# Linear-attention output projection moved to split float32r matmuls, with the weights and gated activations split on chip and the buffers re-laid

A Trainium2 kernel in raw Bass, reviewed for correctness before it was run.

## The reference

~~~python
import numpy as np
import jax
import jax.numpy as jnp
def _softmax(x, axis=-1):
    return jax.nn.softmax(x, axis=axis)
def _gelu(x):
    return jax.nn.gelu(x, approximate=True)
def _silu(x):
    return jax.nn.silu(x)
def _sigmoid(x):
    return jax.nn.sigmoid(x)
def _layernorm(x, axis=-1, eps=1e-05):
    m = jnp.mean(x, axis=axis, keepdims=True)
    v = jnp.var(x, axis=axis, keepdims=True)
    return (x - m) / jnp.sqrt(v + eps)
def _scatter_add(tgt, idx, src, axis=0):
    return tgt.at[idx].add(src)
def _segment_sum(src, seg, n):
    return jax.ops.segment_sum(src, seg, n)
kernel_name = 'mk_perceiver_d1_seqx_r4_82156e'
def setup_inputs(seed: int=0):
    np.random.seed(seed)
    _w = jnp.asarray
    def _rec_inputs():
        import jax
        import jax.numpy as jnp
        _rk = jax.random.key(seed)
        x = 0.0002417 + 0.9998 * jax.random.normal(jax.random.fold_in(_rk, 1), (64, 32, 256), jnp.float32)
        _lenS = 32 - jax.random.randint(jax.random.fold_in(_rk, 7), (64,), 0, max(1, 32 // 4) + 1, jnp.int32)
        _lenS2 = 257 - jax.random.randint(jax.random.fold_in(_rk, 8), (64,), 0, max(1, 257 // 4) + 1, jnp.int32)
        _ctx_1024P = jax.random.normal(jax.random.fold_in(_rk, 11), (64, 16, 256), jnp.float32)
        _ctx_1024c = jax.random.dirichlet(jax.random.fold_in(_rk, 511), 0.3 * jnp.ones((16,), jnp.float32), (64, 257))
        _ctx_1024t = jnp.einsum('bsk,bkd->bsd', _ctx_1024c, _ctx_1024P)
        _ctx_1024t = _ctx_1024t * jax.lax.rsqrt(jnp.mean(jnp.square(_ctx_1024t)) + 1e-12) * 0.953939
        ctx_1024 = 7.22013e-05 + 1.00017 * (_ctx_1024t + 0.3 * jax.random.normal(jax.random.fold_in(_rk, 611), (64, 257, 256), jnp.float32))
        return (x, ctx_1024)
    x, ctx_1024 = _rec_inputs()
    def _L0_xattn_setup():
        import jax, jax.numpy as jnp
        import numpy as np
        D_MODEL = 256
        B, S = (4, 512)
        key = jax.random.key(seed)
        ks = jax.random.split(key, 10)
        s = 1.0 / np.sqrt(D_MODEL)
        return {'k': jax.random.normal(ks[0], (B, S, D_MODEL), jnp.float32), 'v': jax.random.normal(ks[1], (B, S, D_MODEL), jnp.float32), 'q': jax.random.normal(ks[2], (B, S, D_MODEL), jnp.float32), 'Wk': jax.random.normal(ks[3], (D_MODEL, D_MODEL), jnp.float32) * s, 'Wv': jax.random.normal(ks[4], (D_MODEL, D_MODEL), jnp.float32) * s, 'bv': jnp.zeros((D_MODEL,), jnp.float32), 'Wq': jax.random.normal(ks[5], (D_MODEL, D_MODEL), jnp.float32) * s, 'bq': jnp.zeros((D_MODEL,), jnp.float32), 'Wo': jax.random.normal(ks[6], (D_MODEL, D_MODEL), jnp.float32) * s, 'bo': jnp.zeros((D_MODEL,), jnp.float32)}
    _L0_xattn_all = _L0_xattn_setup()
    _L0_xattn_in = {k: v for k, v in _L0_xattn_all.items() if k in ('Wk', 'Wv', 'bv', 'Wq', 'bq', 'Wo', 'bo')}
    del _L0_xattn_all
    def _L0_attn_setup():
        import jax, jax.numpy as jnp
        import numpy as np
        B, T, DIM = (2, 256, 256)
        H, D = (16, 64)
        key = jax.random.key(seed)
        k1, k2, k3, k4 = jax.random.split(key, 4)
        s = DIM ** (-0.5)
        return {'x': jax.random.normal(k1, (B, T, DIM), jnp.float32), 'w_qkv': jax.random.normal(k2, (DIM, 3 * H * D), jnp.float32) * s, 'w_gate': jax.random.normal(k3, (DIM, H * D), jnp.float32) * s, 'w_out': jax.random.normal(k4, (H * D, DIM), jnp.float32) * s}
    _L0_attn_all = _L0_attn_setup()
    _L0_attn_in = {k: v for k, v in _L0_attn_all.items() if k in ('w_qkv', 'w_gate', 'w_out')}
    del _L0_attn_all
    def _L0_ffn_setup():
        import jax, jax.numpy as jnp
        import numpy as np
        NUM_EXPERTS = 8
        TOP_K = 2
        DIM = 256
        HIDDEN = 1024
        B, S = (2, 256)
        key = jax.random.key(seed)
        k_x, k_g, k_1, k_2, k_3 = jax.random.split(key, 5)
        s_d = 1.0 / np.sqrt(DIM)
        s_h = 1.0 / np.sqrt(HIDDEN)
        return {'x': jax.random.normal(k_x, (B, S, DIM), dtype=jnp.float32), 'gate_w': jax.random.normal(k_g, (NUM_EXPERTS, DIM), dtype=jnp.float32) * s_d, 'w1': jax.random.normal(k_1, (NUM_EXPERTS, HIDDEN, DIM), dtype=jnp.float32) * s_d, 'w2': jax.random.normal(k_2, (NUM_EXPERTS, DIM, HIDDEN), dtype=jnp.float32) * s_h, 'w3': jax.random.normal(k_3, (NUM_EXPERTS, HIDDEN, DIM), dtype=jnp.float32) * s_d}
    _L0_ffn_all = _L0_ffn_setup()
    _L0_ffn_in = {k: v for k, v in _L0_ffn_all.items() if k in ('gate_w', 'w1', 'w2', 'w3')}
    del _L0_ffn_all
    return {'x': x, 'ctx_1024': ctx_1024, 'L0_xattn_Wk': _L0_xattn_in['Wk'], 'L0_xattn_Wv': _L0_xattn_in['Wv'], 'L0_xattn_bv': _L0_xattn_in['bv'], 'L0_xattn_Wq': _L0_xattn_in['Wq'], 'L0_xattn_bq': _L0_xattn_in['bq'], 'L0_xattn_Wo': _L0_xattn_in['Wo'], 'L0_xattn_bo': _L0_xattn_in['bo'], 'L0_attn_w_qkv': _L0_attn_in['w_qkv'], 'L0_attn_w_gate': _L0_attn_in['w_gate'], 'L0_attn_w_out': _L0_attn_in['w_out'], 'L0_ffn_gate_w': _L0_ffn_in['gate_w'], 'L0_ffn_w1': _L0_ffn_in['w1'], 'L0_ffn_w2': _L0_ffn_in['w2'], 'L0_ffn_w3': _L0_ffn_in['w3']}
def reference(x, ctx_1024, L0_xattn_Wk, L0_xattn_Wv, L0_xattn_bv, L0_xattn_Wq, L0_xattn_bq, L0_xattn_Wo, L0_xattn_bo, L0_attn_w_qkv, L0_attn_w_gate, L0_attn_w_out, L0_ffn_gate_w, L0_ffn_w1, L0_ffn_w2, L0_ffn_w3):
    import jax
    import jax.numpy as jnp
    def _L0_xattn_ref(k, v, q, Wk, Wv, bv, Wq, bq, Wo, bo):
        import jax, jax.numpy as jnp
        import numpy as np
        D_MODEL = 256
        B, S = (4, 512)
        kp = jnp.einsum('bsd,ed->bse', k, Wk)
        vp = jnp.einsum('bsd,ed->bse', v, Wv) + bv
        qp = jnp.einsum('bsd,ed->bse', q, Wq) + bq
        scale = 1.0 / jnp.sqrt(jnp.float32(kp.shape[-1]))
        scores = jnp.einsum('bqd,bkd->bqk', qp, kp) * scale
        probs = jax.nn.softmax(scores, axis=-1)
        ctx = jnp.einsum('bqk,bkd->bqd', probs, vp)
        return jnp.einsum('bqd,ed->bqe', ctx, Wo) + bo
    def _L0_attn_ref(x, w_qkv, w_gate, w_out):
        import jax, jax.numpy as jnp
        import numpy as np
        B, T, DIM = (2, 256, 256)
        H, D = (16, 64)
        b, t, c = x.shape
        qkv = (x @ w_qkv).reshape(b, t, 3, H, D)
        q, k, v = (qkv[:, :, 0], qkv[:, :, 1], qkv[:, :, 2])
        gate = jax.nn.sigmoid((x @ w_gate).reshape(b, t, H, D))
        q = jax.nn.elu(q) + 1.0
        k = jax.nn.elu(k) + 1.0
        k_cum = jnp.cumsum(k, axis=1)
        kv = jnp.cumsum(k[..., None, :] * v[..., :, None], axis=1)
        numerator = jnp.einsum('bthj,bthij->bthi', q, kv)
        denominator = jnp.einsum('bthj,bthj->bth', q, k_cum)
        out = numerator / (denominator[..., None] + 1e-06)
        out = out * gate
        return out.reshape(b, t, H * D) @ w_out
    def _L0_ffn_ref(x, gate_w, w1, w2, w3):
        import jax, jax.numpy as jnp
        import numpy as np
        NUM_EXPERTS = 8
        TOP_K = 2
        DIM = 256
        HIDDEN = 1024
        B, S = (2, 256)
        orig_shape = x.shape
        xt = x.reshape(-1, orig_shape[-1])
        scores = xt @ gate_w.T
        top_vals, top_idx = jax.lax.top_k(scores, TOP_K)
        top_w = jax.nn.softmax(top_vals, axis=-1)
        combine = jnp.einsum('tke,tk->te', jax.nn.one_hot(top_idx, NUM_EXPERTS, dtype=xt.dtype), top_w)
        h = jax.nn.silu(jnp.einsum('td,ehd->eth', xt, w1)) * jnp.einsum('td,ehd->eth', xt, w3)
        ye = jnp.einsum('eth,edh->etd', h, w2)
        y = jnp.einsum('te,etd->td', combine, ye)
        return y.reshape(orig_shape)
    x = x + _L0_xattn_ref(ctx_1024, ctx_1024, _layernorm(x, axis=-1), L0_xattn_Wk, L0_xattn_Wv, L0_xattn_bv, L0_xattn_Wq, L0_xattn_bq, L0_xattn_Wo, L0_xattn_bo)
    x = x + _L0_attn_ref(_layernorm(x, axis=-1), L0_attn_w_qkv, L0_attn_w_gate, L0_attn_w_out)
    x = x + _L0_ffn_ref(_layernorm(x, axis=-1), L0_ffn_gate_w, L0_ffn_w1, L0_ffn_w2, L0_ffn_w3)
    return x
_drawn_inputs = setup_inputs
def setup_inputs(seed=0):
    import zlib
    import numpy as np
    out = dict(_drawn_inputs(seed))
    spreads = {'L0_xattn_bv': (0.0, 0.1), 'L0_xattn_bq': (0.0, 0.1), 'L0_xattn_bo': (0.0, 0.1)}
    factors = {}
    for name, (base, spread) in spreads.items():
        noise = np.random.default_rng([zlib.crc32(name.encode()), seed]).standard_normal(out[name].shape)
        drawn = base * np.exp(spread * noise) if base else spread * noise
        out[name] = jnp.asarray(drawn.astype(out[name].dtype))
    for name, factor in factors.items():
        out[name] = (out[name] * factor).astype(out[name].dtype)
    return out
~~~

## The kernel before

This version passed the check below.

Parts that the change does not touch are left out, as marked.

~~~python
from contextlib import ExitStack
import numpy as np
import concourse.bass as bass
from concourse import mybir
F32 = mybir.dt.float32
F32R = mybir.dt.float32r
I32 = mybir.dt.int32
U32 = mybir.dt.uint32
ALU = mybir.AluOpType
ACT = mybir.ActivationFunctionType
AX = mybir.AxisListType
P = 128
B, T, D = 64, 32, 256
S = 257
DC = D // P
BT = P // T
NT = B // BT
KC = S // P
H, HD = 16, 64
HF = H * HD
FC = HF // P
E, HID = 8, 1024
HC = HID // P
TOP = 2
SLOT_TILES = (TOP * NT * P + E * (P - 1)) // P
SLOTS = SLOT_TILES * P
MAXT = NT
LN_EPS = 1e-5
DEN_EPS = 1e-6
C_ID = 0
C_MASK = C_ID + P
C_TWOS = C_MASK + T
C_LOW = C_TWOS + P
C_ONES = C_LOW + P
C_BATCH = C_ONES + P
C_IOTA = C_BATCH + BT
C_STEP = C_IOTA + E
C_TILE = C_STEP + MAXT
# ... lines 39 to 42 left out
C_END = C_EPS2 + 1
def constants():
# ... lines 45 to 50 left out
    c[:, C_ONES:C_ONES + P] = 1.0
    c[:, C_BATCH:C_BATCH + BT] = p[:, None] // T == np.arange(BT)[None, :]
    c[:, C_IOTA:C_IOTA + E] = np.arange(E)
    c[:, C_STEP:C_STEP + MAXT] = P * np.arange(MAXT)
# ... lines 55 to 59 left out
    return c
def wait(eng, sem, value):
    if isinstance(value, int) and value <= 0:
        return
    eng.wait_ge(sem, value)
def skewed(eng, step, first, lo, hi, last):
    for t in range(first, lo):
# ... lines 67 to 77 left out
def build(nc, ctx, a, out):
    BASE = 16512
    TOP_ADDR = 229344
    EXP_BYTES = 2 * DC * HID * 4
    W13_AT = TOP_ADDR - E * EXP_BYTES
    EARLY = 2
    LATE_AT = W13_AT + EARLY * EXP_BYTES
    slab = ctx.enter_context(nc.sbuf_tensor("slab", [P, (TOP_ADDR - BASE) // 4], F32))
    at = {"low": BASE, "late": LATE_AT}
    def place(name, shape, dtype=F32, where="low"):
        n = 4
        for d in shape[1:]:
            n *= d
        t = nc.alloc_sbuf_tensor_at(name, shape, dtype, offset=at[where])
        at[where] += (n + 31) // 32 * 32
        return t
    con = place("con", [P, C_END])
    bn6 = [place(f"bn6_{i}", [P, NT, 6]) for i in range(3)]
    mean = [place(f"mean{i}", [P, NT]) for i in range(3)]
    rstd = [place(f"rstd{i}", [P, NT]) for i in range(3)]
    half = place("half", [P, NT])
    sq = place("sq", [P, NT])
    eps = place("eps", [P, 1])
    tile_e = place("tile_e", [P, SLOT_TILES], I32)
    slot_row = place("slot_row", [P, SLOT_TILES], I32)
    slot_w = place("slot_w", [P, SLOT_TILES])
    experts_at = at["low"]
    x_all = place("x_all", [P, NT, D])
    gw = place("gw", [P, DC, E])
    w_out = place("w_out", [P, FC, D])
    shared = at["low"]
    w13 = nc.alloc_sbuf_tensor_at("w13", [P, E, 2, DC, HID], F32, offset=W13_AT)
    ident = con[:, C_ID:C_ID + P]
    ones = con[:, C_ONES:C_ONES + P]
    wa_hi = nc.alloc_sbuf_tensor_at("wa_hi", [P, DC, 4 * HF], F32R, offset=TOP_ADDR - 2 * DC * 4 * HF * 4)
    wa_lo = nc.alloc_sbuf_tensor_at("wa_lo", [P, DC, 4 * HF], F32R, offset=TOP_ADDR - DC * 4 * HF * 4)
    SW = 512
    NPIECE = DC * 4 * HF // SW
    assert NPIECE == NT
    wq = place("wq", [P, DC, D], where="late")
    wk = place("wk", [P, DC, D], where="late")
    wv = place("wv", [P, DC, D], where="late")
    wo = place("wo", [P, DC, D], where="late")
    stage = place("stage", [P, 2, SW], where="late")
    ctx_n = place("ctx_n", [P, 2, BT, KC, D], where="late")
    ctx_t = place("ctx_t", [P, 2, BT, DC, S])
    ctx_l = place("ctx_l", [BT, 2, D])
    bqc = place("bqc", [P, DC])
    bvc = place("bvc", [P, DC])
    bor = place("bor", [1, D])
    bvb = place("bvb", [P, DC, P])
    m_qk = place("m_qk", [P, DC, D])
    c_qk = place("c_qk", [P, DC])
    w_vo = place("w_vo", [P, DC, D])
    bias = place("bias", [P, D])
    xn = place("xn", [P, 2, D])
    xnT = place("xnT", [P, 2, DC, P])
    qkT = place("qkT", [P, 2, DC, P])
    mx = place("mx", [P, 2, 1])
    nmx = place("nmx", [P, 2, 1])
    rs = place("rs", [P, 2, 1])
    rrs = place("rrs", [P, 2, 1])
    prob = place("prob", [P, 2, S + 3])
    p_last = place("p_last", [P, 2, BT])
    pT = place("pT", [P, 2, KC, P])
    pTl = place("pTl", [BT, 2, P])
    cn = place("cn", [P, D])
    cT = place("cT", [P, DC, P])
    zero = place("zero", [P, D])
    assert at["low"] <= W13_AT and at["late"] <= TOP_ADDR - 2 * DC * 4 * HF * 4, (at, W13_AT)
    at["low"], at["late"] = shared, LATE_AT
    att = place("att", [P, 2, FC, 2, T], where="late")
    den = place("den", [P, 2, FC * 2 * T], where="late")
    neg = place("neg", [P, 2, 512], where="late")
    ex = place("ex", [P, 2, 512], where="late")
    xn2 = place("xn2", [P, 2, D], where="late")
    assert at["late"] <= TOP_ADDR - 2 * DC * 4 * HF * 4
    qT = place("qT", [P, FC, 2 * P])
    kT = place("kT", [P, FC, 2 * P])
    xT_hi = place("xT_hi", [P, DC, 2 * P], F32R)
    xT_lo = place("xT_lo", [P, DC, 2 * P], F32R)
    v_sb = place("v_sb", [P, 2, HF])
    goT = place("goT", [P, 2, FC, 2 * P])
    assert at["low"] <= W13_AT, (at, W13_AT)
    PC = 1024
    at["low"] = experts_at + 10 * PC * 4
    at["late"] = LATE_AT
    xn3 = place("xn3", [P, NT, D], where="late")
    assert at["late"] <= LATE_AT + EXP_BYTES
    xT3 = place("xT3", [P, 2, DC, P])
    IN_SLOTS = 4
    sc = place("sc", [P, NT, E])
    m8 = place("m8", [P, NT, 8])
    i8 = place("i8", [P, NT, 8], U32)
    i8f = place("i8f", [P, NT, 8])
    first = place("first", [P, NT, E])
    second = place("second", [P, NT, E])
    both = place("both", [P, NT, E])
    scan = [place(f"scan{i}", [P, NT + 8, E]) for i in range(2)]
    cmp = place("cmp", [P, E, MAXT])
    tiles = [place(f"tiles{i}", [P, 4 + E]) for i in range(2)]
    slot = place("slot", [P, NT, E])
    prod = place("prod", [P, NT, E])
    posf = place("posf", [P, TOP * NT])
    pos = place("pos", [P, TOP * NT], I32)
    pos_tile = place("pos_tile", [P, TOP * NT], I32)
    pos_in = place("pos_in", [P, TOP * NT], I32)
# ... lines 185 to 194 left out
    spare = place("spare", [P, SLOT_TILES])
    assert at["low"] <= W13_AT, (at, W13_AT)
    at["low"] = experts_at
    w_hi = place("w_hi", [P, 6, PC], F32R)
    w_lo = place("w_lo", [P, 6, PC], F32R)
# ... lines 200 to 206 left out
    y_sb = place("y_sb", [P, D])
    assert at["low"] <= W13_AT, (at, W13_AT)
    ps = ctx.enter_context(nc.psum_tensor("ps", [P, 8, 512], F32))
    xn_d = nc.dram_tensor("xn_d", ((NT + 1) * P, D), F32, kind="Internal").ap()
    def sem(name):
        return ctx.enter_context(nc.semaphore(name))
    l_con, l_wx, l_wo, l_z = (sem(n) for n in ("l_con", "l_wx", "l_wo", "l_z"))
    XQ = 4
    l_x = [sem(f"l_x{q}") for q in range(XQ)]
    l_stage = [sem("l_stage0"), sem("l_stage1")]
    l_ctxT = [sem("l_ctxT0"), sem("l_ctxT1")]
    l_ctxN = [sem("l_ctxN0"), sem("l_ctxN1")]
    l_w13 = sem("l_w13")
    s_st, s_var, s_part, s_sqrt, s_rstd, s_bvb, s_mm, s_ev, s_zero, s_split_hi, s_split_lo = (
        sem(n) for n in ("s_st", "s_var", "s_part", "s_sqrt", "s_rstd", "s_bvb", "s_mm", "s_ev", "s_zero", "s_split_hi", "s_split_lo"))
    (x_ln, x_tr, x_xnT, x_qk, x_qkT, x_sc, x_max, x_nmax, x_exp, x_plast, x_pt, x_pT, x_pv, x_norm, x_ct, x_cT,
     x_out, x_bias, x_x1, x_bn) = (sem("x_" + n) for n in (
         "ln", "tr", "xnT", "qk", "qkT", "sc", "max", "nmax", "exp", "plast", "pt", "pT", "pv", "norm", "ct", "cT",
         "out", "bias", "x1", "bn"))
    (a_ln, a_tr, a_hi, a_lo, a_qk, a_neg, a_e, a_qku, a_gt, a_gtu, a_v, a_vu, a_sc, a_att, a_den, a_de, a_rec, a_norm,
     a_num, a_o, a_y, a_x2, a_bn) = (sem("a_" + n) for n in (
         "ln", "tr", "hi", "lo", "qk", "neg", "e", "qk_used", "gate", "gate_used", "v", "v_used", "sc", "att", "den",
         "de", "rec", "norm", "num", "o", "y", "x2", "bn"))
    g_ln, g_tr, g_xT, g_mm, g_sc, g_max, g_idx, r_step, r_d, r_e1, r_sum, r_in, r_tab, r_map, r_done = (
        sem(n) for n in ("g_ln", "g_tr", "g_xT", "g_mm", "g_sc", "g_max", "g_idx", "r_step", "r_d", "r_e1",
                         "r_sum", "r_in", "r_tab", "r_map", "r_done"))
    g_keep = sem("g_keep")
    o_init = sem("o_init")
    (f_xs, f_xtr, f_xh, f_xl, f_up, f_dn, f_uhi, f_ulo, f_dhi, f_dlo, f_silu, f_h, f_t, f_hh, f_hl, f_y,
     f_st) = (sem("f_" + n) for n in (
         "xs", "xtr", "xh", "xl", "up", "dn", "uhi", "ulo", "dhi", "dlo", "silu", "h", "t", "hh", "hl",
         "y", "st"))
    f_w2 = [sem("f_w2a"), sem("f_w2b")]
    block = ctx.enter_context(nc.Block())
    X_LO, X_HI = 4, 12
    @block.sync
    def _(sp):
        for buf, name in ((wq, "Wq"), (wk, "Wk"), (wv, "Wv"), (wo, "WoT")):
            sp.dma_start(buf[:, :, :], a[name].rearrange("(c p) n -> p c n", p=P)).then_inc(l_wx, 16)
        for buf, name in ((bqc, "bq"), (bvc, "bv"), (bor, "bo")):
            sp.dma_start(buf[:, :], a[name]).then_inc(l_wx, 16)
        sp.dma_start(con[:, :], a["con"]).then_inc(l_con, 16)
        for q in range(XQ):
            n = NT // XQ
            sp.dma_start(x_all[:, q * n:(q + 1) * n, :], a["x"][:, q * n:(q + 1) * n, :]).then_inc(l_x[q], 16)
        def load(t, p):
            if not valid(t, NT):
# ... lines 254 to 257 left out
            sp.dma_start(ctx_n[:, p, :, :, :].rearrange("p b c d -> p (b c d)"), a["ctxN"][t, :, :]).then_inc(l_ctxN[p], 16)
            sp.dma_start(ctx_l[:, p, :], a["ctxL"][t, :, :]).then_inc(l_ctxN[p], 16)
            wait(sp, s_split_lo, t - 1)
            sp.dma_start(stage[:, p, :], a["w_a"][:, bass.ds(t * SW, SW)]).then_inc(l_stage[p], 16)
        for t in range(2):
            load(t, t)
        sp.dma_start(w_out[:, :, :], a["w_out"].rearrange("(c p) n -> p c n", p=P)).then_inc(l_wo, 16)
        sp.dma_start(gw[:, :, :], a["gate"].rearrange("(c p) n -> p c n", p=P)).then_inc(l_wo, 16)
        for t in range(2, X_LO):
            load(t, t % 2)
        with sp.Fori(0, (X_HI - X_LO) // 2) as i:
            for u in range(2):
                load(X_LO + 2 * i + u, u)
        for t in range(X_HI, NT):
            load(t, t % 2)
        def load_expert(e):
            sp.dma_start(w13[:, e, :, :, :].rearrange("p w c h -> p (w c h)"), a["w13"][e, :, :]).then_inc(l_w13, 16)
        for e in range(EARLY):
            load_expert(e)
        sp.wait_ge(a_v, 4 * NT // 2)
        for e in range(E // 2, E):
            load_expert(e)
        sp.wait_ge(a_num, NT // 2)
        sp.wait_ge(a_o, BT * NT // 2)
        for e in range(EARLY + 1, E // 2):
            load_expert(e)
        sp.wait_ge(a_x2, NT // 2)
        sp.dma_start(out[0:NT * P, :].rearrange("(t p) d -> p t d", p=P), x_all[:, :, :]).then_inc(o_init, 16)
        for q in range(XQ):
            sp.wait_ge(g_ln, (q + 1) * NT // XQ)
            ts = slice(q * NT // XQ, (q + 1) * NT // XQ)
            sp.dma_start(xn_d[ts.start * P:ts.stop * P, :].rearrange("(t p) d -> p t d", p=P), xn3[:, ts, :]).then_inc(g_keep, 16)
        sp.wait_ge(g_keep, 16 * XQ)
        sp.wait_ge(g_tr, NT)
        load_expert(EARLY)
        def load_w2(t):
            e = sp.value_load(tile_e[0:1, bass.ds(t, 1)], min_val=0, max_val=E - 1)
            for c in range(2):
                wait(sp, f_dlo, 2 * (t - 1) + c + 1)
                sp.dma_start(w2_sb[:, c * HC // 2:(c + 1) * HC // 2, :].rearrange("p c d -> p (c d)"),
                             a["w2"][bass.ds(e, 1), :, c * HC // 2 * D:(c + 1) * HC // 2 * D].rearrange("e p n -> (e p) n")).then_inc(f_w2[c], 16)
        sp.wait_ge(r_done, 1)
        load_w2(0)
        with sp.Fori(1, SLOT_TILES) as t:
            load_w2(t)
        sp.wait_ge(f_st, 16 * SLOT_TILES)
    @block.gpsimd
    def _(pool):
# ... lines 306 to 312 left out
        with pool.Fori(0, NT // 2) as i:
            for p in range(2):
# ... lines 315 to 321 left out
                pool.tensor_tensor(lo_all[:, bass.ds(t * SW, SW)], stage[:, p, :],
                                   hi_all[:, bass.ds(t * SW, SW)].bitcast(F32), ALU.subtract).then_inc(s_split_lo, 1)
        def gather(t):
            if not valid(t, SLOT_TILES):
# ... lines 326 to 345 left out
    def _(pe):
        def mm3(dst, l_hi, l_lo, r_hi, r_lo, first, last):
            pe.matmul(dst, l_hi, r_hi, start=first, stop=False)
            pe.matmul(dst, l_hi, r_lo, start=False, stop=False)
# ... lines 350 to 390 left out
        def scores(t, p):
# ... lines 392 to 396 left out
            for dc in range(DC):
                for b in range(BT):
                    m = pe.matmul(ps[b * T:(b + 1) * T, p, 0:S], qkT[:, p, dc, b * T:(b + 1) * T], ctx_t[:, p, b, dc, :],
                                  start=dc == 0, stop=dc == DC - 1, tile_position=(0, b * T))
            m.then_inc(x_sc, 1)
        def p_tr(t, p):
# ... lines 403 to 406 left out
            for kc in range(KC):
                pe.transpose(ps[:, 4, kc * P:(kc + 1) * P], prob[:, p, kc * P:(kc + 1) * P], ident)
            pe.transpose(ps[0:BT, 4, KC * P:(KC + 1) * P], p_last[:, p, :], ident).then_inc(x_pt, 1)
        def pv(t, p):
            if not valid(t, NT):
# ... lines 412 to 416 left out
            for kc in range(KC):
                for b in range(BT):
                    m = pe.matmul(ps[b * T:(b + 1) * T, 5, 0:D], pT[:, p, kc, b * T:(b + 1) * T], ctx_n[:, p, b, kc, :],
                                  start=False, stop=kc == KC - 1, tile_position=(0, b * T), skip_group_check=True)
# ... lines 421 to 446 left out
        NR = NT // 2
        def a_trs(r):
            if not valid(r, NR):
                return
            wait(pe, a_ln, 2 * r + 2)
            wait(pe, a_o, 4 * r - 4)
            for dc in range(DC):
                for s in range(2):
                    m = pe.transpose(ps[:, 7, dc * 2 * P + s * P:dc * 2 * P + (s + 1) * P],
                                     xn2[:, s, dc * P:(dc + 1) * P], ident)
            m.then_inc(a_tr, 1)
        def across(bank, f):
            for half in range(2):
                cols = slice(f + half * P, f + (half + 1) * P)
                for dc in range(DC):
                    m = mm3(ps[:, bank, half * 2 * P:(half + 1) * 2 * P], wa_hi[:, dc, cols], wa_lo[:, dc, cols],
                            xT_hi[:, dc, :], xT_lo[:, dc, :], dc == 0, dc == DC - 1)
            return m
# ... lines 465 to 475 left out
        def a_values(r):
            for n in range(4):
# ... lines 478 to 480 left out
                for dc in range(DC):
                    m = mm3(ps[:, n, :], xT_hi[:, dc, s * P:(s + 1) * P], xT_lo[:, dc, s * P:(s + 1) * P],
                            wa_hi[:, dc, f:f + 512], wa_lo[:, dc, f:f + 512], dc == 0, dc == DC - 1)
                m.then_inc(a_v, 1)
        def a_scores(r):
            wait(pe, a_qku, 8 * r + 8)
            wait(pe, a_o, 4 * r)
            for s in range(2):
                for c in range(FC):
                    for b in range(BT):
                        tok = slice(s * P + b * T, s * P + (b + 1) * T)
                        for h in range(2):
                            rows = slice(h * HD, (h + 1) * HD)
                            m = pe.matmul(ps[b * T:(b + 1) * T, 4 + h, (s * FC + c) * T:(s * FC + c + 1) * T],
                                          kT[rows, c, tok], qT[rows, c, tok], start=True, stop=True,
                                          tile_position=(h * HD, b * T))
            m.then_inc(a_sc, 1)
        def a_dens(r):
            wait(pe, a_att, 2 * r + 2)
            for s in range(2):
                pe.matmul(ps[:, 4 + s, :], con[:, C_TWOS:C_TWOS + P], att[:, s, :, :, :].rearrange("p c h t -> p (c h t)"),
                          start=True, stop=True).then_inc(a_den, 1)
        def a_nums(r):
            wait(pe, a_norm, 2 * r + 2)
            wait(pe, a_x2, r)
            wait(pe, a_vu, 4 * r + 4)
            for s in range(2):
                for c in range(FC):
                    for h in range(2):
                        for b in range(BT):
                            rows = slice(b * T, (b + 1) * T)
                            m = pe.matmul(ps[h * HD:(h + 1) * HD, 4 + b, (2 * c + s) * T:(2 * c + s + 1) * T],
                                          v_sb[rows, s, (2 * c + h) * HD:(2 * c + h + 1) * HD], att[rows, s, c, h, :],
                                          start=True, stop=True, tile_position=(b * T, h * HD))
            m.then_inc(a_num, 1)
        def a_proj(r, u):
            wait(pe, a_o, 4 * r + 4)
            for s in range(2):
                for c in range(FC):
                    m = pe.matmul(ps[:, 6, s * D:(s + 1) * D], goT[:, u, c, s * P:(s + 1) * P], w_out[:, c, :],
                                  start=c == 0, stop=c == FC - 1)
            m.then_inc(a_y, 1)
        def astep(r, u):
            now, before = valid(r, NR), valid(r - 1, NR)
            if now:
                wait(pe, a_lo, r + 1)
                a_qks(r, range(0, 2))
            if before:
                a_dens(r - 1)
            if now:
                a_qks(r, range(2, 8))
                a_gates(r)
            if before:
                a_nums(r - 1)
            if now:
                a_values(r)
            a_trs(r + 1)
            if before:
                a_proj(r - 1, 1 - u)
            if now:
                a_scores(r)
        a_trs(0)
        pe.wait_ge(s_split_lo, NPIECE)
        pe.wait_ge(l_wo, 32)
        for r in range(NR + 1):
            astep(r, r % 2)
# ... lines 547 to 580 left out
        def up(t):
# ... lines 582 to 584 left out
            for c in range(4):
                wait(pe, f_silu if c % 2 == 0 else f_h, 2 * t - 1 + c // 2)
                wait(pe, f_ulo, 4 * t + c + 1)
                for dc in range(DC):
                    cols = slice(dc * 512, (dc + 1) * 512)
                    m = mm3(ps[:, c, :], xh[:, dc, :], xl[:, dc, :], w_hi[:, c, cols], w_lo[:, c, cols],
                            dc == 0, dc == DC - 1)
                m.then_inc(f_up, 1)
        def down(t):
# ... lines 594 to 597 left out
            for c in range(HC):
                half_ = c // (HC // 2)
                if c % (HC // 2) == 0:
                    wait(pe, f_dlo, 2 * t + half_ + 1)
                cols = slice(c % (HC // 2) * D, (c % (HC // 2) + 1) * D)
                m = mm3(ps[:, 7, 0:D], hh[:, c, :], hl[:, c, :], w_hi[:, 4 + half_, cols], w_lo[:, 4 + half_, cols],
                        c == 0, c == HC - 1)
                if c % (HC // 2) == HC // 2 - 1:
# ... lines 606 to 627 left out
    def _(act):
        act.wait_ge(s_mm, 1)
        act.activation(m_qk[:, :, :], ps[:, 0, :].rearrange("p (c d) -> p c d", c=DC), ACT.Copy).then_inc(s_ev, 1)
        act.wait_ge(s_mm, 2)
        act.activation(c_qk[:, :], ps[:, 1, 0:DC], ACT.Copy).then_inc(s_ev, 1)
        act.wait_ge(s_mm, 3)
        act.activation(w_vo[:, :, :], ps[:, 2, :].rearrange("p (c d) -> p c d", c=DC), ACT.Copy).then_inc(s_ev, 1)
        act.wait_ge(s_mm, 4)
        act.activation(bias[:, :], ps[:, 3, 0:D], ACT.Copy).then_inc(s_ev, 3)
        def deviation(n):
            act.wait_ge(s_var, n + 1)
            act.activation(rstd[n][:, :], rstd[n][:, :], ACT.Sqrt, bias=eps[:, 0:1]).then_inc(s_sqrt, 1)
        deviation(0)
        def xT_ev(t, p):
# ... lines 642 to 644 left out
            wait(act, x_qk, t - 1)
            act.activation(xnT[:, p, :, :], ps[:, 2, 0:D].rearrange("p (c d) -> p c d", c=DC), ACT.Copy).then_inc(x_xnT, 1)
        def qk_ev(t, p):
            if not valid(t, NT):
# ... lines 649 to 661 left out
        def pT_ev(t, p):
# ... lines 663 to 665 left out
            wait(act, x_pv, t - 1)
            act.activation(pT[:, p, :, :], ps[:, 4, 0:KC * P].rearrange("p (c d) -> p c d", c=KC), ACT.Copy)
            act.activation(pTl[:, p, :], ps[0:BT, 4, KC * P:(KC + 1) * P], ACT.Copy).then_inc(x_pT, 1)
        def cT_ev(t, p):
            if not valid(t, NT):
                return
            wait(act, x_ct, t + 1)
            wait(act, x_out, t)
            act.activation(cT[:, :, :], ps[:, 6, 0:D].rearrange("p (c d) -> p c d", c=DC), ACT.Copy).then_inc(x_cT, 1)
        def xstep(t, p):
            xT_ev(t + 2, p)
            exp(t, p)
            qk_ev(t + 1, 1 - p)
            pT_ev(t, p)
            cT_ev(t - 1, 1 - p)
        skewed(act, xstep, -2, X_LO, X_HI, NT + 1)
        deviation(1)
        NR = NT // 2
        def a_hi_ev(r):
            if not valid(r, NR):
                return
            wait(act, a_tr, r + 1)
            wait(act, a_v, 4 * r)
            act.activation(xT_hi[:, :, :], ps[:, 7, :].rearrange("p (c d) -> p c d", c=DC), ACT.Copy).then_inc(a_hi, 1)
        def elu_parts(r, ns):
            for n in ns:
                wait(act, a_qk, 8 * r + n + 1)
                wait(act, a_e, 8 * r + n - 1)
                act.activation(neg[:, n % 2, :], ps[:, n % 4, :], ACT.Relu, scale=-1.0).then_inc(a_neg, 1)
                wait(act, a_neg, 8 * r + n + 1)
                wait(act, a_qku, 8 * r + n - 1)
                act.activation(ex[:, n % 2, :], neg[:, n % 2, :], ACT.Exp, scale=-1.0).then_inc(a_e, 1)
        def den_ev(r):
            for s in range(2):
                wait(act, a_den, 2 * r + s + 1)
                act.activation(den[:, s, :], ps[:, 4 + s, :], ACT.Identity, bias=con[:, C_EPS2:C_EPS2 + 1]).then_inc(a_de, 1)
        def astep(r, u):
            now, before = valid(r, NR), valid(r - 1, NR)
            if now:
                elu_parts(r, range(0, 2))
            if before:
                den_ev(r - 1)
            if now:
                elu_parts(r, range(2, 8))
                for n in range(4):
                    wait(act, a_gt, 4 * r + n + 1)
                    wait(act, a_y, r - 1)
                    act.activation(goT[:, u, 2 * n:2 * n + 2, :].rearrange("p c n -> p (c n)"), ps[:, n, :], ACT.Tanh,
                                   scale=0.5).then_inc(a_gtu, 1)
                for n in range(4):
                    s, j = n // 2, n % 2
                    wait(act, a_v, 4 * r + n + 1)
                    wait(act, a_num, r)
                    act.activation(v_sb[:, s, j * 512:(j + 1) * 512], ps[:, n, :], ACT.Copy).then_inc(a_vu, 1)
            a_hi_ev(r + 1)
        a_hi_ev(0)
        for r in range(NR + 1):
            astep(r, r % 2)
        deviation(2)
        def gstep(t, p):
            wait(act, g_tr, t + 1)
            wait(act, g_mm, t - 1)
            act.activation(xT3[:, p, :, :], ps[:, p, 0:D].rearrange("p (c d) -> p c d", c=DC), ACT.Copy).then_inc(g_xT, 1)
        skewed(act, gstep, 0, 4, NT, NT)
        act.wait_ge(r_d, 1)
        act.activation(e1[:, :], dv[:, :], ACT.Exp).then_inc(r_e1, 1)
        def up_hi(t, cs, e):
            if not valid(t, SLOT_TILES):
                return
            for c in cs:
                wait(act, f_up, 4 * (t - 1) + c + 1)
                act.activation(w_hi[:, c, :].rearrange("p (c n) -> p c n", c=DC),
                               w13[:, bass.ds(e, 1), c % 2, :, c // 2 * 512:(c // 2 + 1) * 512].rearrange("p a c n -> p (a c) n"),
                               ACT.Copy).then_inc(f_uhi, 1)
        def down_hi(t):
            if not valid(t, SLOT_TILES):
                return
            for c in range(2):
                wait(act, f_w2[c], 16 * (t + 1))
                wait(act, f_dn, 2 * (t - 1) + c + 1)
                src = w2_sb[:, c * HC // 2:(c + 1) * HC // 2, :].rearrange("p c d -> p (c d)")
                act.activation(w_hi[:, 4 + c, :], src, ACT.Copy).then_inc(f_dhi, 1)
        def silu(t, j):
            if not valid(t, SLOT_TILES):
# ... lines 750 to 753 left out
        def x_hi(t):
# ... lines 755 to 757 left out
            wait(act, f_up, 4 * t)
            act.activation(xh[:, :, :], ps[:, 6, 0:D].rearrange("p (c d) -> p c d", c=DC), ACT.Copy).then_inc(f_xh, 1)
        def y_ev(t):
            if not valid(t, SLOT_TILES):
# ... lines 762 to 765 left out
        def h_hi(t):
            if not valid(t, SLOT_TILES):
                return
            wait(act, f_t, t + 1)
            act.activation(hh[:, :, :], ps[:, 4:6, :].rearrange("p a (c d) -> p (a c) d", c=4), ACT.Copy).then_inc(f_hh, 1)
        def expert(t):
            return act.value_load(tile_e[0:1, bass.ds(t, 1)], min_val=0, max_val=E - 1) if valid(t, SLOT_TILES) else None
# ... lines 773 to 795 left out
    def _(dve):
# ... lines 797 to 800 left out
        def variance(n, done):
            even, odd = (lambda k: bn6[n][:, :, k]), (lambda k: bn6[n][:, :, 3 + k])
            dve.wait_ge(done, NT)
            dve.tensor_tensor(mean[n][:, :], even(1), odd(1), ALU.add).then_inc(s_part, 1)
            dve.tensor_tensor(half[:, :], even(1), odd(1), ALU.subtract).then_inc(s_part, 1)
            dve.tensor_tensor(rstd[n][:, :], even(2), odd(2), ALU.add).then_inc(s_part, 1)
            dve.wait_ge(s_part, 7 * n + 3)
# ... lines 808 to 817 left out
        def normed(dst, t, n, done):
            dve.tensor_scalar(dst, row(t), mean[n][:, bass.ds(t, 1)], rstd[n][:, bass.ds(t, 1)],
                              ALU.subtract, ALU.mult).then_inc(done, 1)
        dve.memset(eps[:, :], LN_EPS)
        for q in range(XQ):
# ... lines 823 to 842 left out
        def last_row(t, p):
# ... lines 844 to 846 left out
            dve.reciprocal(rrs[:, p, :], rs[:, p, :])
            dve.tensor_scalar(p_last[:, p, :], con[:, C_BATCH:C_BATCH + BT], prob[:, p, S - 1:S], None,
                              ALU.mult).then_inc(x_plast, 1)
        def norm(t, p):
# ... lines 851 to 874 left out
        NR = NT // 2
        def a_lns(r):
# ... lines 877 to 879 left out
            for s in range(2):
                normed(xn2[:, s, :], 2 * r + s, 1, a_ln)
        def a_lo_ev(r):
            if not valid(r, NR):
                return
            wait(dve, a_hi, r + 1)
            dve.tensor_tensor(xT_lo[:, :, :], ps[:, 7, :].rearrange("p (c d) -> p c d", c=DC), xT_hi[:, :, :].bitcast(F32),
                              ALU.subtract).then_inc(a_lo, 1)
        def masks(r):
            mask = con[:, C_MASK:C_MASK + T].rearrange("p (a b t) -> p a b t", a=1, b=1).to_broadcast([P, 2, FC, T])
            wait(dve, a_sc, r + 1)
            for h in range(2):
                dve.tensor_tensor(att[:, :, :, h, :], ps[:, 4 + h, :].rearrange("p (s c t) -> p s c t", s=2, c=FC), mask,
                                  ALU.mult).then_inc(a_att, 1)
        def elu(r, n):
            if not valid(r, NR):
                return
            wait(dve, a_e, 8 * r + n + 1)
            wait(dve, a_sc, r)
            dst = kT if n % 2 else qT
            dve.scalar_tensor_tensor(dst[:, n // 2 * 2:n // 2 * 2 + 2, :].rearrange("p c n -> p (c n)"), ps[:, n % 4, :], 0.0,
                                     ex[:, n % 2, :], ALU.max, ALU.add).then_inc(a_qku, 1)
        def recip(r, k):
            if not valid(r, NR):
                return
            s, half_ = k // 2, slice(k % 2 * 256, (k % 2 + 1) * 256)
            wait(dve, a_de, 2 * r + s + 1)
            dve.reciprocal(den[:, s, half_], den[:, s, half_]).then_inc(a_rec, 1)
        def norm_att(r):
            for s in range(2):
                wait(dve, a_rec, 4 * r + 2 * s + 2)
                a = att[:, s, :, :, :].rearrange("p c h t -> p (c h t)")
                dve.tensor_tensor(a, a, den[:, s, :], ALU.mult).then_inc(a_norm, 1)
        def gated(r, u):
            wait(dve, a_num, r + 1)
            for b in range(BT):
                g = goT[:, u, :, :].rearrange("p c (s b t) -> p (c s) b t", s=2, b=BT)[:, :, b, :]
                num = ps[:, 4 + b, :].rearrange("p (n t) -> p n t", t=T)
                dve.scalar_tensor_tensor(g, g, 1.0, num, ALU.add, ALU.mult).then_inc(a_o, 1)
        def x2(r):
            rows = x_all[:, bass.ds(2 * r, 2), :].rearrange("p a d -> p (a d)")
            wait(dve, a_y, r + 1)
            dve.tensor_tensor(rows, ps[:, 6, :], rows, ALU.add).then_inc(a_x2, 1)
        def astep(r, u):
            before = valid(r - 1, NR)
            if before:
                masks(r - 1)
            elu(r, 0)
            elu(r, 1)
            recip(r - 1, 0)
            elu(r, 2)
            recip(r - 1, 1)
            elu(r, 3)
            elu(r, 4)
            recip(r - 1, 2)
            elu(r, 5)
            elu(r, 6)
            recip(r - 1, 3)
            elu(r, 7)
            if before:
                norm_att(r - 1)
            a_lns(r + 1)
            if before:
                gated(r - 1, 1 - u)
            a_lo_ev(r + 1)
            if before:
                x2(r - 1)
                wait(dve, a_x2, r)
                for s in range(2):
                    stats_of(2 * (r - 1) + s, 2, a_bn)
        dve.wait_ge(s_split_lo, NPIECE)
        dve.wait_ge(l_z, 32)
        a_lns(0)
        a_lo_ev(0)
        for r in range(NR + 1):
            astep(r, r % 2)
        def up_lo(t, cs, e):
            if not valid(t, SLOT_TILES):
                return
            for c in cs:
                wait(dve, f_uhi, 4 * t + c + 1)
                dve.tensor_tensor(w_lo[:, c, :].rearrange("p (c n) -> p c n", c=DC),
                                  w13[:, bass.ds(e, 1), c % 2, :, c // 2 * 512:(c // 2 + 1) * 512].rearrange("p a c n -> p (a c) n"),
                                  w_hi[:, c, :].bitcast(F32).rearrange("p (c n) -> p c n", c=DC), ALU.subtract).then_inc(f_ulo, 1)
        def expert(t):
            return dve.value_load(tile_e[0:1, bass.ds(t, 1)], min_val=0, max_val=E - 1) if valid(t, SLOT_TILES) else None
        variance(2, a_bn)
        def g_lns(t, p):
            if not valid(t, NT):
# ... lines 969 to 987 left out
        def link(m):
            steps[0] += 1
            m.then_inc(r_step, 1)
            dve.wait_ge(r_step, steps[0])
        dve.tensor_tensor(dv[:, :], m8[:, :, 1], m8[:, :, 0], ALU.subtract).then_inc(r_d, 1)
        link(dve.tensor_copy(i8f[:, :, :], i8[:, :, :]))
        iota = con[:, C_IOTA:C_IOTA + E].rearrange("p (a e) -> p a e", a=1).to_broadcast([P, NT, E])
# ... lines 995 to 1044 left out
        for k in range(TOP):
            half_ = slice(k * NT, (k + 1) * NT)
            dve.tensor_tensor(what[:, half_, 0, :], in_tile[:, half_, :],
                              con[:, C_ID1:C_ID1 + NT].rearrange("p (t a) -> p t a", a=1).to_broadcast([P, NT, SLOT_TILES]),
# ... lines 1049 to 1061 left out
        def down_lo(t):
            if not valid(t, SLOT_TILES):
                return
            for c in range(2):
                wait(dve, f_dhi, 2 * t + c + 1)
                src = w2_sb[:, c * HC // 2:(c + 1) * HC // 2, :].rearrange("p c d -> p (c d)")
                dve.tensor_tensor(w_lo[:, 4 + c, :], src, w_hi[:, 4 + c, :].bitcast(F32), ALU.subtract).then_inc(f_dlo, 1)
        def times(t, j):
            if not valid(t, SLOT_TILES):
                return
            wait(dve, f_up, 4 * t + 2 * j + 2)
            wait(dve, f_silu, 2 * t + j + 1)
            cols = slice(j * 512, (j + 1) * 512)
            dve.tensor_tensor(h_sb[:, cols], h_sb[:, cols], ps[:, 2 * j + 1, :], ALU.mult).then_inc(f_h, 1)
        def x_lo(t):
# ... lines 1077 to 1079 left out
            dve.tensor_tensor(xl[:, :, :], ps[:, 6, 0:D].rearrange("p (c d) -> p c d", c=DC), xh[:, :, :].bitcast(F32),
                              ALU.subtract).then_inc(f_xl, 1)
        def h_lo(t):
            if not valid(t, SLOT_TILES):
                return
            wait(dve, f_hh, t + 1)
            dve.tensor_tensor(hl[:, :, :], ps[:, 4:6, :].rearrange("p a (c d) -> p (a c) d", c=4), hh[:, :, :].bitcast(F32),
                              ALU.subtract).then_inc(f_hl, 1)
        def fstep(t):
            e = expert(t + 1)
# ... lines 1090 to 1104 left out
def kernel(x, ctx_1024, L0_xattn_Wk, L0_xattn_Wv, L0_xattn_bv, L0_xattn_Wq, L0_xattn_bq, L0_xattn_Wo, L0_xattn_bo,
           L0_attn_w_qkv, L0_attn_w_gate, L0_attn_w_out, L0_ffn_gate_w, L0_ffn_w1, L0_ffn_w2, L0_ffn_w3):
    import concourse.bacc as bacc
    from concourse.bass_utils import run_bass_kernel_spmd
    ctx4 = np.asarray(ctx_1024).reshape(NT, BT, S, D)
    w1, w3, w2 = (np.asarray(w) for w in (L0_ffn_w1, L0_ffn_w3, L0_ffn_w2))
    arrays = {
        "con": constants(),
        "x": np.asarray(x).reshape(NT, P, D).transpose(1, 0, 2),
        "ctxT": ctx4.transpose(0, 3, 1, 2).reshape(NT, DC, P, BT, S).transpose(0, 2, 3, 1, 4).reshape(NT, P, BT * DC * S),
        "ctxN": ctx4[:, :, :KC * P].reshape(NT, BT, KC, P, D).transpose(0, 3, 1, 2, 4).reshape(NT, P, BT * KC * D),
        "ctxL": ctx4[:, :, S - 1],
        "Wq": np.asarray(L0_xattn_Wq), "Wk": np.asarray(L0_xattn_Wk), "Wv": np.asarray(L0_xattn_Wv),
# ... lines 1118 to 1120 left out
        "w_a": np.concatenate([np.asarray(L0_attn_w_qkv), np.asarray(L0_attn_w_gate)], axis=1)
                 .reshape(DC, P, 4 * HF).transpose(1, 0, 2).reshape(P, DC * 4 * HF),
        "w_out": np.asarray(L0_attn_w_out),
        "gate": np.asarray(L0_ffn_gate_w).T,
        "w13": np.stack([w1, w3], axis=1).reshape(E, 2, HID, DC, P).transpose(0, 4, 1, 3, 2).reshape(E, P, 2 * DC * HID),
# ... lines 1126 to 1129 left out
    for name, value in arrays.items():
        value = np.ascontiguousarray(value)
        ins[f"in_{name}"] = value
        args[name] = nc.dram_tensor(f"in_{name}", value.shape, F32, kind="ExternalInput").ap()
    out = nc.dram_tensor("out_x", ((NT + 1) * P, D), F32, kind="ExternalOutput").ap()
# ... lines 1135 to 1138 left out
~~~

## The change

The output projection of the linear-attention layer ran as plain fp32 matmuls. This version runs it as three float32r products, as the other large matmuls already do. The weights are split once into `w_out_hi` (over `w_out`) and `w_out_lo`. Each round's gated activations are split into `goh` and `gol` (over `goT`) by ScalarE and VectorE. `xn2` moves to the low region to make room, and the load of expert 3 now waits for the last projection.

~~~diff
--- before.py
+++ after.py
@@ -103,8 +103,9 @@
     slot_w = place("slot_w", [P, SLOT_TILES])
     experts_at = at["low"]
     x_all = place("x_all", [P, NT, D])
     gw = place("gw", [P, DC, E])
+    w_out_hi = nc.alloc_sbuf_tensor_at("w_out_hi", [P, FC, D], F32R, offset=at["low"])
     w_out = place("w_out", [P, FC, D])
     shared = at["low"]
     w13 = nc.alloc_sbuf_tensor_at("w13", [P, E, 2, DC, HID], F32, offset=W13_AT)
     ident = con[:, C_ID:C_ID + P]
@@ -149,16 +150,19 @@
     att = place("att", [P, 2, FC, 2, T], where="late")
     den = place("den", [P, 2, FC * 2 * T], where="late")
     neg = place("neg", [P, 2, 512], where="late")
     ex = place("ex", [P, 2, 512], where="late")
-    xn2 = place("xn2", [P, 2, D], where="late")
+    w_out_lo = place("w_out_lo", [P, FC, D], F32R, "late")
+    goh = place("goh", [P, FC, 2 * P], F32R, "late")
     assert at["late"] <= TOP_ADDR - 2 * DC * 4 * HF * 4
     qT = place("qT", [P, FC, 2 * P])
     kT = place("kT", [P, FC, 2 * P])
     xT_hi = place("xT_hi", [P, DC, 2 * P], F32R)
     xT_lo = place("xT_lo", [P, DC, 2 * P], F32R)
     v_sb = place("v_sb", [P, 2, HF])
+    gol = nc.alloc_sbuf_tensor_at("gol", [P, 2, FC, 2 * P], F32R, offset=at["low"])
     goT = place("goT", [P, 2, FC, 2 * P])
+    xn2 = place("xn2", [P, 2, D])
     assert at["low"] <= W13_AT, (at, W13_AT)
     PC = 1024
     at["low"] = experts_at + 10 * PC * 4
     at["late"] = LATE_AT
@@ -226,8 +230,9 @@
     (a_ln, a_tr, a_hi, a_lo, a_qk, a_neg, a_e, a_qku, a_gt, a_gtu, a_v, a_vu, a_sc, a_att, a_den, a_de, a_rec, a_norm,
      a_num, a_o, a_y, a_x2, a_bn) = (sem("a_" + n) for n in (
          "ln", "tr", "hi", "lo", "qk", "neg", "e", "qk_used", "gate", "gate_used", "v", "v_used", "sc", "att", "den",
          "de", "rec", "norm", "num", "o", "y", "x2", "bn"))
+    a_gh, a_gl, a_wh, a_wl, a_wr = (sem("a_" + n) for n in ("gate_hi", "gate_lo", "w_out_hi", "w_out_lo", "w_out_round"))
     g_ln, g_tr, g_xT, g_mm, g_sc, g_max, g_idx, r_step, r_d, r_e1, r_sum, r_in, r_tab, r_map, r_done = (
         sem(n) for n in ("g_ln", "g_tr", "g_xT", "g_mm", "g_sc", "g_max", "g_idx", "r_step", "r_d", "r_e1",
                          "r_sum", "r_in", "r_tab", "r_map", "r_done"))
     g_keep = sem("g_keep")
@@ -277,9 +282,9 @@
         sp.wait_ge(a_v, 4 * NT // 2)
         for e in range(E // 2, E):
             load_expert(e)
         sp.wait_ge(a_num, NT // 2)
-        sp.wait_ge(a_o, BT * NT // 2)
+        sp.wait_ge(a_y, NT // 2)
         for e in range(EARLY + 1, E // 2):
             load_expert(e)
         sp.wait_ge(a_x2, NT // 2)
         sp.dma_start(out[0:NT * P, :].rearrange("(t p) d -> p t d", p=P), x_all[:, :, :]).then_inc(o_init, 16)
@@ -513,13 +518,15 @@
                                           v_sb[rows, s, (2 * c + h) * HD:(2 * c + h + 1) * HD], att[rows, s, c, h, :],
                                           start=True, stop=True, tile_position=(b * T, h * HD))
             m.then_inc(a_num, 1)
         def a_proj(r, u):
-            wait(pe, a_o, 4 * r + 4)
+            wait(pe, a_gl, 4 * r + 4)
+            wait(pe, a_wr, 4)
             for s in range(2):
+                rows = slice(s * P, (s + 1) * P)
                 for c in range(FC):
-                    m = pe.matmul(ps[:, 6, s * D:(s + 1) * D], goT[:, u, c, s * P:(s + 1) * P], w_out[:, c, :],
-                                  start=c == 0, stop=c == FC - 1)
+                    m = mm3(ps[:, 6, s * D:(s + 1) * D], goh[:, c, rows], gol[:, u, c, rows], w_out_hi[:, c, :], w_out_lo[:, c, :],
+                            c == 0, c == FC - 1)
             m.then_inc(a_y, 1)
         def astep(r, u):
             now, before = valid(r, NR), valid(r - 1, NR)
             if now:
@@ -694,8 +701,22 @@
                 act.activation(neg[:, n % 2, :], ps[:, n % 4, :], ACT.Relu, scale=-1.0).then_inc(a_neg, 1)
                 wait(act, a_neg, 8 * r + n + 1)
                 wait(act, a_qku, 8 * r + n - 1)
                 act.activation(ex[:, n % 2, :], neg[:, n % 2, :], ACT.Exp, scale=-1.0).then_inc(a_e, 1)
+        def pair(t, n):
+            return t[:, 2 * n:2 * n + 2, :].rearrange("p c n -> p (c n)")
+        def w_out_round():
+            act.wait_ge(l_wo, 32)
+            for n in range(4):
+                act.activation(pair(goh, n), pair(w_out, n), ACT.Copy).then_inc(a_wh, 1)
+            for n in range(4):
+                act.wait_ge(a_wl, n + 1)
+                act.activation(pair(w_out_hi, n), pair(goh, n).bitcast(F32), ACT.Copy).then_inc(a_wr, 1)
+        def gated_hi(r, u):
+            wait(act, a_o, 4 * r + 4)
+            wait(act, a_y, r)
+            for n in range(4):
+                act.activation(pair(goh, n), pair(goT[:, u, :, :], n), ACT.Copy).then_inc(a_gh, 1)
         def den_ev(r):
             for s in range(2):
                 wait(act, a_den, 2 * r + s + 1)
                 act.activation(den[:, s, :], ps[:, 4 + s, :], ACT.Identity, bias=con[:, C_EPS2:C_EPS2 + 1]).then_inc(a_de, 1)
@@ -711,14 +732,20 @@
                     wait(act, a_gt, 4 * r + n + 1)
                     wait(act, a_y, r - 1)
                     act.activation(goT[:, u, 2 * n:2 * n + 2, :].rearrange("p c n -> p (c n)"), ps[:, n, :], ACT.Tanh,
                                    scale=0.5).then_inc(a_gtu, 1)
+                if before:
+                    gated_hi(r - 1, 1 - u)
                 for n in range(4):
                     s, j = n // 2, n % 2
                     wait(act, a_v, 4 * r + n + 1)
                     wait(act, a_num, r)
                     act.activation(v_sb[:, s, j * 512:(j + 1) * 512], ps[:, n, :], ACT.Copy).then_inc(a_vu, 1)
+            elif before:
+                gated_hi(r - 1, 1 - u)
             a_hi_ev(r + 1)
+            if r == 0:
+                w_out_round()
         a_hi_ev(0)
         for r in range(NR + 1):
             astep(r, r % 2)
         deviation(2)
@@ -915,8 +942,19 @@
             for b in range(BT):
                 g = goT[:, u, :, :].rearrange("p c (s b t) -> p (c s) b t", s=2, b=BT)[:, :, b, :]
                 num = ps[:, 4 + b, :].rearrange("p (n t) -> p n t", t=T)
                 dve.scalar_tensor_tensor(g, g, 1.0, num, ALU.add, ALU.mult).then_inc(a_o, 1)
+        def pair(t, n):
+            return t[:, 2 * n:2 * n + 2, :].rearrange("p c n -> p (c n)")
+        def gated_lo(r, u):
+            for n in range(4):
+                wait(dve, a_gh, 4 * r + n + 1)
+                dve.tensor_tensor(pair(gol[:, u, :, :], n), pair(goT[:, u, :, :], n), pair(goh, n).bitcast(F32), ALU.subtract).then_inc(a_gl, 1)
+        def w_out_lows():
+            for n in range(4):
+                dve.wait_ge(a_wh, n + 1)
+                dve.tensor_tensor(pair(w_out_lo, n), pair(w_out, n), pair(goh, n).bitcast(F32),
+                                  ALU.subtract).then_inc(a_wl, 1)
         def x2(r):
             rows = x_all[:, bass.ds(2 * r, 2), :].rearrange("p a d -> p (a d)")
             wait(dve, a_y, r + 1)
             dve.tensor_tensor(rows, ps[:, 6, :], rows, ALU.add).then_inc(a_x2, 1)
@@ -940,9 +978,12 @@
                 norm_att(r - 1)
             a_lns(r + 1)
             if before:
                 gated(r - 1, 1 - u)
+                gated_lo(r - 1, 1 - u)
             a_lo_ev(r + 1)
+            if r == 0:
+                w_out_lows()
             if before:
                 x2(r - 1)
                 wait(dve, a_x2, r)
                 for s in range(2):
~~~

## The check

The check is the build for the chip, then a run in the instruction-level simulator with its race detector on. The run must end, and the outputs must be finite and agree with the reference within bounds. The ways it can end:

A. it passes
B. a data race: two accesses to the same memory (SBUF, PSUM or DRAM) that nothing orders, a PSUM bank conflict among them
C. a semaphore race: a wait that different increments can meet, or an increment or clear that is not ordered with a wait and can change what the wait sees
D. deadlock or hang: instructions wait on each other for ever, whether the build finds the cycle, the simulator stops, or the run times out
E. NaN or inf turns up in an output or on the way
F. wrong values: finite, but they differ from the reference by more than the check allows
G. a read of memory that was never written or still holds another tile's data, or an access out of bounds
H. the build refuses the kernel: no space, an operand or instruction that the hardware rules do not allow, or a check of the builder such as low-precision accumulation
I. the chip stops the program with an error

## The review, before the run

**Space.** The late region runs from 131040 to 163808, where `wa_hi` starts, so it holds 32768 bytes. `att`, `den`, `neg` and `ex` take 4096 each; `w_out_lo` and `goh` take 8192 each. That fills it exactly, and the assert uses `<=`. In the low region `xn2` adds 2048 after `goT`, about 71.7 KB above `experts_at`. The expert phase already needs more than that below `W13_AT`, so it fits.

**Overlaps between phases.**
- `w_out_lo` and `goh` lie over `ctx_n`. ACT and DVE write them in `astep(0)`, after `deviation(1)` and `variance(1)`. Those follow the last cross-attention tile, so all `pv` reads are over.
- They also fill expert 3's slot exactly. The load now has `sp.wait_ge(a_y, NT // 2)`. The eighth `a_y` follows PE's last read of both, so the old `a_o` wait would have been too early and the new one is right.
- `xn3` covers only the first 16384 late bytes and touches neither.
- `xn2` starts 45056 bytes above `shared`. Cross-attention buffers end about 40.3 KB above it, so there is no overlap. Routing buffers reuse the area only after the attention rounds.

**Weight split.** ACT waits `l_wo` at 32 (two DMAs), then writes four `goh` pairs with `a_wh`. DVE waits `a_wh` n+1, reads `w_out` and `goh`, and writes `w_out_lo` with `a_wl`. ACT waits `a_wl` n+1 before overwriting `w_out` pair n through `w_out_hi`. This covers DVE's read, ACT's own read, and the read of `goh` after its write. PE waits `a_wr` at 4, which also carries all of `a_wl`. Copying an already rounded value rounds to itself.

**Gated split, round r.**
- `gated_hi` waits `a_o` at 4r+4, so all four DVE writes of `goT` have landed. It also waits `a_y` at r, so the previous `a_proj` has finished with `goh`.
- `gated_lo` waits `a_gh` at 4r+n+1. That orders ACT's read of pair n before the in-place write, and DVE's own earlier `goT` writes before its read.
- PE waits `a_gl` at 4r+4, which implies `a_gh` and `a_o`.
- Tanh rewrites `goT[:, u]` two rounds later behind `a_y` at r-1, which is `a_proj(r-2)`.

**First reuse of `goh`.** This deserves the least trust, because `gated_hi(0)` has no `a_y` wait (the value is 0). The prior readers are DVE, closed by `a_wl`, and ACT's second copy pass. That pass precedes `den_ev(0)` on the in-order ACT queue. `den_ev(0)` leads through `a_de`, `a_rec`, `a_norm`, `a_num` and `a_o` back to `gated_hi(0)`. The old code already depends on in-order ACT completion, with `x_pT` only on the second copy.

**Deadlock.** In step r, ACT stops in `gated_hi(r-1)` until DVE's `gated(r-1)`, which needs `a_nums(r-1)`. PE reaches that after `a_gates(r)` and needs only `a_vu` of the previous round, `a_x2` at r-1 and `a_norm`. DVE passes `elu(r, 7)` because ACT finished `elu_parts` earlier. ACT then releases `gated_lo`, and PE's `a_values` does not depend on it. At r=0, `w_out_round` follows `a_hi_ev(1)` and `w_out_lows` follows `a_lo_ev(1)`, so they meet. At r=8 the `elif before` branch supplies the last `gated_hi`.

**PSUM.** Bank 6 is written after `a_gl`, hence after all `gated` reads. `x2` waits `a_y`, and the next `a_nums` waits `a_x2`. The s=1 group starts after the s=0 group is complete, so clearing the written-bits loses no sum.

**Semaphores.** Each of the five new ones has one incrementing engine and is never cleared. The totals of 4 or 32 match the waits.

**Types and numerics.** Every matmul operand is F32R, written by a Copy or subtract with F32R output, as `xT_hi` and `xT_lo` are. The pairs cover all eight chunks. Only lo×lo is dropped, so routing should not move.

A 86%, B 5%, C 1%, D 2%, E 1%, F 2%, G 1%, H 2%, I 0%.

Forecast: A

## The result

The version passed the check. It also gave the right result on a Trainium2 chip.

## An earlier try

An earlier version of this change failed with a data race:

~~~text
RaceCondition: Single-core race (core 0)
WRITE(goh_107) without proper synchronization with prior op WRITE(w13_69) that updates l_w13 to 112, but this WRITE only waited on l_w13 >= 0. The prior op is SDMA packets on HWDGE queue of SP (qSPDynamicHW) engines 0,1,2,3,4,5,6,7,8,9,10,11,12,13,14,15 (#84 on engine 0).
Prior Instruction I-294 :  SP DMACopy wait:S[a_o]>=32 out=[dt.float32@w13_69_set+12288:[[32768, 128], [1, 4096]]] in=[dt.float32@in_w13_set+1572864:[[4096, 128], [1, 4096]]] queue=qSPDynamicHW mode=Copy oob_is_err=True cce_op=AluOpType.bypass single_packet=False ant_dge_precooked=True  update:S[l_w13]+=16
Current Instruction I-6692 : ACT Activation wait:S[a_y]>=7 out=[dt.float32r@goh_107_set:[[2048, 128], [1, 512]]] in=[dt.float32@goT_114_set+2048:[[4096, 128], [1, 512]], 0, 1, 0] func=ActivationFunctionType.Copy  update:S[a_gate_hi]++1
~~~

From that version to this one:

~~~diff
--- before.py
+++ after.py
@@ -277,19 +277,19 @@
             load(t, t % 2)
         def load_expert(e):
             sp.dma_start(w13[:, e, :, :, :].rearrange("p w c h -> p (w c h)"), a["w13"][e, :, :]).then_inc(l_w13, 16)
         for e in range(EARLY):
             load_expert(e)
         sp.wait_ge(a_v, 4 * NT // 2)
         for e in range(E // 2, E):
             load_expert(e)
         sp.wait_ge(a_num, NT // 2)
-        sp.wait_ge(a_o, BT * NT // 2)
+        sp.wait_ge(a_y, NT // 2)
         for e in range(EARLY + 1, E // 2):
             load_expert(e)
         sp.wait_ge(a_x2, NT // 2)
         sp.dma_start(out[0:NT * P, :].rearrange("(t p) d -> p t d", p=P), x_all[:, :, :]).then_inc(o_init, 16)
         for q in range(XQ):
             sp.wait_ge(g_ln, (q + 1) * NT // XQ)
             ts = slice(q * NT // XQ, (q + 1) * NT // XQ)
             sp.dma_start(xn_d[ts.start * P:ts.stop * P, :].rearrange("(t p) d -> p t d", p=P), xn3[:, ts, :]).then_inc(g_keep, 16)
         sp.wait_ge(g_keep, 16 * XQ)
~~~

## Which parts matter

Each of these was run through the same check:

- the change without its part at lines 919 to 945 (from `def x2(r):`) of the kernel before: deadlocked ("DeadlockException: Deadlock detected! / simulate(): machine quiescent with 44 timeline(s) still parked — deadlock: /   core 0 I-1673: parked on DeviceAcquire { device: Engine { engine: PE, component: WAIT_STAGE }, role: OTHER, parts: DeviceParts { mask: 65535, mode: 0 } }")

## Why

The change holds because each new buffer laid over an old one has a semaphore chain from its last user to the next writer. The runs bear on two of these chains. The others rest on the code and the passing check.

**Expert 3's slot, end of the layer.** `w_out_lo` and `goh` fill late bytes 16384 to 32768, which is exactly `w13[:, 3]`. `sp.wait_ge(a_y, NT // 2)` holds that load until `a_y` is 8. The eighth `a_y` comes from the last matmul of `a_proj(7)`, which waited for `a_gl` at 32. That count implies all 32 `a_gh`, so ACT's last write of `goh`, DVE's last read and PE's last read are all over.

The earlier try kept `sp.wait_ge(a_o, BT * NT // 2)`, which is 32. `gated_hi(7)` waits for that same value, `wait(act, a_o, 4 * r + 4)`, plus `a_y` at 7. One event released both the DMA and ACT's copy. The detector named this pair: the load that brings `l_w13` to 112 (the seventh load, expert 3), and an Activation with `wait:S[a_y]>=7` that writes `goh`.

**The handshake for the weights.** In code order, ACT's `astep(0)` ends with `a_hi_ev(1)` and then `w_out_round`. That helper makes four copies into `goh` and then waits at `act.wait_ge(a_wl, n + 1)`. The only increments of `a_wl` are in `w_out_lows`, which stands on DVE after `a_lo_ev(1)` in its `astep(0)`.

The run without lines 919 to 945 lacks both VectorE additions. ACT then waits for an increment that nothing issues. It never reaches `elu_parts(1, ...)`, so DVE's `elu(1, 0)`, next after `masks(0)`, waits for `a_e` at 9. The tool names I-1673, parked on acquiring PE's wait stage, as one of 44 parked timelines. Which wait holds that stage, the text does not show.

**Overwriting `w_out` in place.** ACT writes `w_out_hi` pair n only after DVE has read `w_out` pair n, because of `a_wl`. The source is the rounded copy in `goh`. If ACT rounded in place before DVE read, the low part would come out zero (not run).

**`goh` from round to round.** `wait(act, a_y, r)` places `gated_hi(r)` after `a_proj(r-1)`, which itself followed DVE's reads through `a_gl`. In round 0 that wait is empty. The chain is then `a_wl` for DVE and, for the second copy pass, ACT's queue order up to `den_ev(0)` and from there `a_de`, `a_rec`, `a_norm`, `a_num` and `a_o` back to `gated_hi(0)`. By the code it is not the sole guard: `a_o` at 4r+4 follows `a_nums(r)`, which waited for `a_x2` at r, and `x2(r-1)` had waited for `a_y` at r (a version without the wait was not run).

**`gol` over `goT`.** `wait(dve, a_gh, 4 * r + n + 1)` orders ACT's read of a pair before DVE's write over it. Tanh returns to the same half two rounds later, behind `wait(act, a_y, r - 1)`.

**Last round.** The `elif before` branch issues `gated_hi(7)` when `now` is false. Without it `a_gh` stops at 28 while `gated_lo(7)` needs 29, and DVE stalls (not run).

**Bank 6.** Its two groups run one after the other. The Trainium skill's PSUM page says a first matmul clears the written-bits of the bank and not the data, so the finished sums of `s = 0` survive.

**Not settled.** Only two slips were run. Nothing shown measures the accuracy margin, the speed, or the need for each remaining wait.

## On a chip

This version gave the right result on a Trainium2 chip, so a correct chip run is not in doubt. A simulator pass alone leaves open the real timing between engines and DMA and the real rounding of float32r; nothing shown gives the chip run's error, its time, or how many runs were made.

## The review in hindsight

The forecast was right. The deciding step was the one on expert 3's slot: "so the old `a_o` wait would have been too early and the new one is right". The review computed that `w_out_lo` and `goh` fill that slot exactly, then asked what the eighth `a_y` implies. The earlier try failed at exactly this place with the old wait.

The argument there was narrower than the fault. It spoke of "PE's last read of both", while the detector named ACT's write. Setting the two waits side by side shows it: the DMA waited for `a_o` at 32, and so does `gated_hi(7)`, so the load could collide with the write itself and not just with a later read. The conclusion is unaffected, since `a_y` at 8 covers both.

The review gave least trust to the first reuse of `goh`. Its chain through `a_wl` and `den_ev(0)` to `a_o` is sound, and the detector accepted it. The only failure shown at a buffer's edge was at the other end of the same buffer's life, where it is handed over to the expert load.

The deadlock paragraph placed `w_out_round` after `a_hi_ev(1)` and `w_out_lows` after `a_lo_ev(1)` and said that they meet. The run without the VectorE part, which also lacked `gated_lo`, deadlocked; by the code ACT stops at the first `a_wl` wait, so it depends on that meeting.

## What to carry to other kernels

When a change adds a buffer inside memory that a later DMA will fill, re-derive that DMA's wait from the last write and the last read of the new buffer. A wait that suited the old tenant can be the very event that releases the new tenant's last writer, as `a_o` at 32 was here. When a split is shared between two engines, find the issuing line for each increment the other engine waits for: with one half missing, the run here deadlocked.
